# A change to a kernel

A Trainium2 kernel in raw Bass. Each change is traced through the code before it is run; then its result is given, and at the end why.

## The inputs

From the reference program:

~~~python
kernel_name = 'mk_macaron_d4_jaxref_r8_278f67'
~~~

The reference program's inputs, by name, type and shape:

~~~text
L0_attn_x: float32 [1, 2048, 128]
L0_attn_Wq: float32 [128, 1024]
L0_attn_Wk: float32 [128, 256]
L0_attn_Wv: float32 [128, 256]
L0_attn_Wconv: float32 [1536, 4]
L0_attn_Wa: float32 [128, 16]
L0_attn_Walpha: float32 [128, 16]
L0_attn_Wb: float32 [128, 4]
L0_attn_A_log: float32 [16]
L0_attn_dt_bias: float32 [16]
L0_attn_norm_w: float32 [64]
L0_attn_Wo: float32 [1024, 128]
L0_ffn_router_w: float32 [8, 128]
L0_ffn_router_b: float32 [8]
L0_ffn_expert_w: float32 [8, 128, 128]
L0_ffn_expert_b: float32 [8, 128]
L1_attn_W_in: float32 [128, 384]
L1_attn_b_in: float32 [384]
L1_attn_W_out: float32 [128, 128]
L1_attn_b_out: float32 [128]
L1_ffn_rw1: float32 [128, 128]
L1_ffn_rb1: float32 [128]
L1_ffn_rw2: float32 [128, 8]
L1_ffn_rb2: float32 [8]
L1_ffn_we1: float32 [8, 128, 512]
L1_ffn_be1: float32 [8, 512]
L1_ffn_we2: float32 [8, 512, 128]
L1_ffn_be2: float32 [8, 128]
L2_attn_guidance_trajectories: float32 [64, 128]
L2_ffn_router_gate: float32 [8, 128]
L2_ffn_w_gate: float32 [8, 512, 128]
L2_ffn_router_up: float32 [8, 128]
L2_ffn_w_up: float32 [8, 512, 128]
L2_ffn_router_down: float32 [8, 512]
L2_ffn_w_down: float32 [8, 128, 512]
L3_attn_a: float32 [128]
L3_attn_b: float32 [128]
L3_attn_w_out: float32 [128, 128]
L3_attn_b_out: float32 [128]
L3_ffn_router_w: float32 [128, 16]
L3_ffn_wg_r: float32 [16, 128, 32]
L3_ffn_wu_r: float32 [16, 128, 32]
L3_ffn_wd_r: float32 [16, 32, 128]
L3_ffn_wg_s: float32 [2, 128, 64]
L3_ffn_wu_s: float32 [2, 128, 64]
L3_ffn_wd_s: float32 [2, 64, 128]
~~~

## The kernel

This version passes the check below. Parts that the changes do not touch are left out, as marked.

~~~python
import numpy as np
import concourse.bass as bass
from concourse import mybir
from contextlib import ExitStack
F32 = mybir.dt.float32
BF16 = mybir.dt.bfloat16
ACT = mybir.ActivationFunctionType
ALU = mybir.AluOpType
AX = mybir.AxisListType
P = 128
D = 128
T = 2048
TB = 512
NB = T // TB
TPB = TB // P
LN_EPS = 1e-5
LEAD = 4
BF16_ONES = 1.0019378662109375
class Counter:
    def __init__(self, sem):
        self.sem, self.start = sem, LEAD
    def at(self, n):
        return n + (self.start + 1)
class Later:
    def __init__(self, counter, by):
        self.counter, self.by, self.sem = counter, by, counter.sem
    def at(self, n):
        return self.counter.at(n + self.by)
class Kit:
    def __init__(self, nc, stack):
        self.nc, self.stack = nc, stack
        self.counters = {n: Counter(stack.enter_context(nc.semaphore(n))) for n in COUNTERS}
        self.stage_tensors = 0
        psum = stack.enter_context(nc.psum_tensor("psum", [P, 8 * TB], F32))
        self.bank = [psum[:, b * TB:(b + 1) * TB] for b in range(8)]
        self.two_banks = [psum[:, b * TB:(b + 2) * TB] for b in (0, 2, 4, 6)]
        self.row_pair = [psum[:, b * TB:(b + 2) * TB] for b in (0, 6)]
    def sbuf(self, name, shape, dtype=F32):
        return self.stack.enter_context(self.nc.sbuf_tensor(name, shape, dtype))
    def counter(self, name):
        return self.counters[name]
# ... lines 42 to 44 left out
    def passed(self, counts):
        for name, n in counts.items():
            self.counters[name].start += n
class Carve:
    def __init__(self, region):
        self.region, self.used = region, 0
    def __call__(self, name, shape, dtype=F32):
        n = int(np.prod(shape[1:])) // (1 if dtype == F32 else 2)
        flat = self.region[0:shape[0], self.used:self.used + n]
        self.used += n
        assert self.used <= self.region.shape[1], name
# ... lines 56 to 60 left out
class Norm:
    def __init__(self, k, st, xn, left=0, apart=False, variance_bank=1, early=False, later=0):
        self.k, self.xn, self.left, self.early = k, xn, left, early
        self.bank1 = k.bank[variance_bank]
        self.square, self.sd = st("ln_square", [P, TB]), st("ln_sd", [P, P])
        self.apart = st("ln_apart", [P, TB]) if apart else None
        self.centred = Later(k.counter("ln_centred"), later)
        self.squared = Later(k.counter("ln_squared"), later)
        self.variance = Later(k.counter("ln_variance"), later)
        self.deviation = Later(k.counter("ln_deviation"), later)
        self.inverted = Later(k.counter("ln_inverted"), later)
        self.spread = Later(k.counter("ln_spread"), later)
        self.normed = Later(k.counter("ln_normed"), later)
        self.copied = k.counter("ln_copied")
# ... lines 75 to 79 left out
    def here(self, n):
        return self.xn[:, bass.ds(n * TB + self.left, TB)]
    def pe_centre(self, pe, n):
        if self.early:
            pe.wait_ge(self.copied.sem, self.copied.at(n - 1))
        else:
            pe.wait_ge(self.normed.sem, self.normed.at(n - 1))
        pe.matmul(self.k.bank[0][:, :], self.k.centre[:, :], self.k.x[:, bass.ts(n, TB)],
                  start=True, stop=True).then_inc(self.centred.sem, 1)
    def act_square(self, act, n):
        act.wait_ge(self.centred.sem, self.centred.at(n))
        act.activation(self.square[:, :], self.k.bank[0][:, :], ACT.Square).then_inc(self.squared.sem, 1)
        copy = act.activation(self.here(n) if self.apart is None else self.apart[:, :], self.k.bank[0][:, :], ACT.Copy)
# ... lines 93 to 109 left out
    def pe_spread(self, pe, n):
        pe.wait_ge(self.inverted.sem, self.inverted.at(n))
        for j in range(TPB):
            mm = pe.matmul(self.bank1[:, j * P:(j + 1) * P], self.k.ident[:, 32 * j:32 * j + 1].to_broadcast([P, P]),
                           self.sd[:, :], start=True, stop=True)
        mm.then_inc(self.spread.sem, 1)
    def dve_norm(self, dve, n, scale=None):
        dve.wait_ge(self.spread.sem, self.spread.at(n))
        here = self.here(n) if self.apart is None else self.xn[:, :]
        centred = here if self.apart is None else self.apart[:, :]
        if scale is None:
            last = dve.tensor_tensor(here, self.bank1[:, :], centred, ALU.mult)
        else:
            last = dve.scalar_tensor_tensor(here, self.bank1[:, :], scale, centred, ALU.mult, ALU.mult)
        last.then_inc(self.normed.sem, 1)
class Route:
    def __init__(self, k, st, name, experts, routers, topk, denominator, rows, bias=None, later=0):
        self.k, self.E, self.R, self.topk, self.denominator, self.bias = k, experts, routers, topk, denominator, bias
        self.rows = rows
        W = self.W = experts * routers
        G = self.G = TPB * routers
        self.logT = k.logT[name]
        self.tok = st(name + "_tok", [P, TPB, W])
        self.top = st(name + "_top", [P, G])
        self.shift = st(name + "_shift", [P, TPB, W])
        self.expo = st(name + "_expo", [P, TPB, W])
        self.score = st(name + "_score", [P, TPB, W])
        self.best = st(name + "_best", [P, G])
        self.chosen = st(name + "_chosen", [P, TPB, W])
        self.sum = st(name + "_sum", [P, 2, G])
        self.comb = st(name + "_comb", [P, TPB, W])
        self.rest = st(name + "_rest", [P, TPB, W])
        self.parts = k.parts[name]
        self.names = [name + "_" + s for s in ("logits", "logits_out", "by_token", "shifted", "exped", "weighed", "turned", "rows")]
        (self.logits, self.logits_out, self.by_token, self.shifted, self.exped, self.weighed,
         self.turned, self.rows_ready) = (Later(k.counter(s), later) for s in self.names)
    def passed(self):
        self.k.passed({n: NB for n in self.names})
    def act_logits_out(self, act, n):
        act.wait_ge(self.logits.sem, self.logits.at(n))
        src = self.k.bank[1][0:self.W, :]
        if self.bias is None:
            act.activation(self.logT[0:self.W, :], src, ACT.Copy).then_inc(self.logits_out.sem, 1)
        else:
            act.activation(self.logT[0:self.W, :], src, ACT.Identity, bias=self.bias).then_inc(self.logits_out.sem, 1)
    def pe_by_token(self, pe, n):
        pe.wait_ge(self.logits_out.sem, self.logits_out.at(n))
        for j in range(TPB):
            mm = pe.transpose(self.k.bank[1][:, j * P:(j + 1) * P], self.logT[:, j * P:(j + 1) * P],
                              self.k.ident[:, :])
# ... lines 160 to 165 left out
    def dve_choose(self, dve, n):
        k, E, G, W, g = self.k, self.E, self.G, self.W, self.by_group
# ... lines 168 to 175 left out
        dve.tensor_tensor(shift, tok, over_e(self.top[:, :]), ALU.subtract).then_inc(self.shifted.sem, 1)
# ... lines 177 to 197 left out
    def dve_weigh(self, dve, n):
        E, G, W, g = self.E, self.G, self.W, self.by_group
# ... lines 200 to 217 left out
        for part in range(3):
            dve.drain()
            dve_src = self.comb if part == 0 else self.rest
            mine3 = self.parts[:, :, part * W:(part + 1) * W]
            last = dve.tensor_copy(mine3, dve_src[:, :, :])
            if part < 2:
                dve.drain()
                dve.tensor_tensor(self.rest[:, :, :], dve_src[:, :, :], mine3, ALU.subtract)
# ... lines 226 to 229 left out
    def pe_turn_back(self, pe, n):
        pe.wait_ge(self.weighed.sem, self.weighed.at(n))
        turned = self.k.bank[1][:, 0:TB // 2].bitcast(BF16)
        for j in range(TPB):
            mm = pe.transpose(turned[:, j * P:(j + 1) * P], self.parts[:, j, :], self.k.ident_bf[:, :])
# ... lines 235 to 239 left out
class Ahead:
    def __init__(self, k, st, stage, w, loaded, xn=None, banks=(1,), later=NB, scratch=None):
        self.k, self.stage, self.w, self.loaded, self.route = k, stage, w, loaded, None
        self.xn = k.xn if xn is None else xn
        self.norm = Norm(k, st, self.xn, variance_bank=banks[0], later=NB, early=(stage == "A1"))
        self.second = Norm(k, st, self.xn, variance_bank=banks[1], later=NB) if len(banks) > 1 else None
        self.scale = w["b"] if stage == "A3" else None
        if stage == "L1":
            self.hidden = (scratch or st)("next_hidden", [P, TB])
            self.r_pre, self.r_hid = Later(k.counter("router_pre"), 0), Later(k.counter("router_hidden"), 0)
            self.route = Route(k, st, "route", 8, 1, 2, "chosen", k.rows, bias=w["rb2"], later=later)
        elif stage == "L2":
            self.route = Route(k, st, "route", 8, 2, 2, "chosen", k.rows, later=later)
        elif stage == "L3":
            self.route = Route(k, st, "wide_route", 16, 1, 2, "chosen+1e-9", k.rows, later=later)
    def pe(self, pe, step, n=0):
        if step == "centre":
            self.norm.pe_centre(pe, n)
# ... lines 258 to 261 left out
        elif self.route is None:
            return
        elif step == "hidden" and self.stage == "L1":
            pe.wait_ge(self.k.loaded, self.loaded)
# ... lines 266 to 270 left out
        elif step == "logits":
            pe.wait_ge(self.k.loaded, self.loaded)
# ... lines 273 to 279 left out
    def act(self, act, step, n=0):
# ... lines 281 to 284 left out
        elif self.route is None:
# ... lines 286 to 295 left out
    def dve(self, dve, step, n=0):
        if step == "invert":
            self.norm.dve_invert(dve, n)
        elif step == "norm":
            self.norm.dve_norm(dve, n, scale=self.scale)
        elif self.route is None:
            return
        elif step == "choose":
# ... lines 304 to 313 stand in the diff
    def block_of(n, more):
        for step in range(steps):
            main(n, step)
            if more > 0:
                route_step(n + 1, step)
            elif route_after:
                route_after(step)
            if more > 1:
                norm_step(n + 2, step)
            elif more == 1 and norm_after:
                norm_after(step)
        main(n, steps)
    with eng.Fori(0, NB - 2) as n:
        block_of(n, 2)
    block_of(NB - 2, 1)
    block_of(NB - 1, 0)
def load_meanwhile(k, block, loads):
    k.loads += len(loads)
    if loads:
        @block.sync
        def _(sp):
# ... lines 335 to 341 stand in the diff
        xn = k.xn
        rows = k.rows
        scaled = st("scaled", [P, 2, TB])
        norm = Norm(k, st, xn, variance_bank=5)
        route = Route(k, st, "route", E, 1, 1, "all", rows, bias=w["router_b"])
        spread, scale, used = (k.counter(x) for x in ("spread", "scaled", "expert_used"))
        y_ready, x_done = k.counter("y_ready"), k.counter("x_done")
        bank_y = k.bank[4]
# ... lines 350 to 355 stand in the diff
                pe.wait_ge(norm.normed.sem, norm.normed.at(n))
                pe.matmul(k.bank[1][0:E, :], w["router"], xn[:, bass.ts(n, TB)],
                          start=True, stop=True).then_inc(route.logits.sem, 1)
            def route_step(n, step):
                if step == 0:
                    logits(n)
                elif step == 1:
                    route.pe_by_token(pe, n)
                elif step == 6:
                    route.pe_turn_back(pe, n)
            def norm_step(n, step):
                if step == 0:
                    norm.pe_centre(pe, n)
                elif step == 2:
                    norm.pe_variance(pe, n)
                elif step == 5:
                    norm.pe_spread(pe, n)
# ... lines 373 to 378 left out
            def expert(n, e):
# ... lines 380 to 387 left out
                pe.matmul(bank_y[:, :], w["expert_w"][:, e, :], scaled[:, e % 2, :],
                          start=(e == 0), stop=False).then_inc(used.sem, 1)
                if e == E - 1:
                    for part in range(3):
                        mm = pe.matmul(bank_y[:, :], k.expert_b_parts[:, part, :], rows[:, bass.ts(n, TB)],
                                       start=False, stop=(part == 2))
                    mm.then_inc(y_ready.sem, 1)
            def norm_after(step):
# ... lines 396 to 402 stand in the diff
            def route_step(n, step):
                if step == 1:
                    route.act_logits_out(act, n)
                elif step == 3:
                    route.act_exp(act, n)
                elif step == 6:
                    route.act_rows(act, n)
            def norm_step(n, step):
                if step == 0:
                    norm.act_square(act, n)
                elif step == 2:
                    norm.act_deviation(act, n)
            def norm_after(step):
                ahead.act(act, {0: 'square', 2: 'deviation'}.get(step))
            def route_after(step):
                ahead.act(act, {0: 'hidden', 1: 'logits', 4: 'exp', 7: 'rows'}.get(step))
            two_ahead(act, lambda n, e: None, E, route_step, norm_step,
                      norm_after=norm_after if ahead else None, route_after=route_after if ahead else None)
        @block.vector
        def _(dve):
            def route_step(n, step):
                if step == 2:
                    route.dve_choose(dve, n)
                elif step == 3:
                    route.dve_weigh(dve, n)
            def norm_step(n, step):
                if step == 4:
                    norm.dve_invert(dve, n)
                elif step == 6:
                    norm.dve_norm(dve, n)
            def expert(n, e):
# ... lines 434 to 436 left out
                dve.wait_ge(used.sem, used.at(n * E + e - 2))
                dve.tensor_tensor(scaled[:, e % 2, :], xn[:, bass.ts(n, TB)], k.bank[2 + e % 2][:, :],
                                  ALU.mult).then_inc(scale.sem, 1)
            def add_to_x(n):
                dve.wait_ge(y_ready.sem, y_ready.at(n))
                xb = k.x[:, bass.ts(n, TB)]
                dve.scalar_tensor_tensor(xb, bank_y[:, :], 0.5, xb, ALU.mult, ALU.add).then_inc(x_done.sem, 1)
            def norm_after(step):
# ... lines 445 to 451 stand in the diff
    k.passed({"spread": NB * E, "scaled": NB * E, "expert_used": NB * E, "y_ready": NB, "x_done": NB})
def top2_silu_ffn(k, w, loads=(), begun=False, follows=None):
    nc, E, C = k.nc, 8, 4
    with ExitStack() as s:
        st = lambda name, shape, dt=F32: s.enter_context(nc.sbuf_tensor(k.fresh(name), shape, dt))
        xn = k.xn
        rows = k.rows
# ... lines 459 to 468 left out
        block = s.enter_context(nc.Block())
        load_meanwhile(k, block, loads)
        ahead = follows(k, st, later=NB) if follows else None
        @block.tensor
        def _(pe):
            def prepare(n, step):
                if step == 0:
                    norm.pe_centre(pe, n)
# ... lines 477 to 508 left out
            def expert(n, e, nxt):
# ... lines 510 to 516 left out
            for step in range(0 if begun else 8):
# ... lines 518 to 520 left out
            with pe.Fori(0, NB - 1) as n:
                for e in range(E):
                    expert(n, e, True)
                    prepare(n + 1, e)
            for e in range(E):
                expert(NB - 1, e, False)
# ... lines 527 to 534 left out
        def _(act):
# ... lines 536 to 556 left out
            def expert(n, e):
# ... lines 558 to 564 left out
            for step in range(0 if begun else 8):
                prepare(0, step)
            with act.Fori(0, NB - 1) as n:
                for e in range(E):
                    expert(n, e)
                    prepare(n + 1, e)
            for e in range(E):
                expert(NB - 1, e)
# ... lines 573 to 578 left out
        def _(dve):
# ... lines 580 to 587 left out
            def expert(n, e):
# ... lines 589 to 599 left out
            for step in range(0 if begun else 8):
                prepare(0, step)
            with dve.Fori(0, NB - 1) as n:
                for e in range(E):
                    expert(n, e)
                    prepare(n + 1, e)
            for e in range(E):
                expert(NB - 1, e)
# ... lines 608 to 618 left out
def top2_linear_ffn(k, w, loads=(), begun=False, follows=None):
    nc, E, C = k.nc, 8, 4
    with ExitStack() as s:
        st = lambda name, shape, dt=F32: s.enter_context(nc.sbuf_tensor(k.fresh(name), shape, dt))
        xn = k.xn
        rows = k.rows
        down_rows = k.down_rows
# ... lines 626 to 632 left out
        down_route = Route(k, st, "down_route", E, 1, 2, "chosen", down_rows)
# ... lines 634 to 638 left out
        block = s.enter_context(nc.Block())
        load_meanwhile(k, block, loads)
        ahead = follows(k, st, later=0, banks=(1, 2)) if follows else None
# ... lines 642 to 644 left out
        def _(pe):
            def prepare(n, step):
                if step == 0:
                    if n > 1:
                        pe.wait_ge(down_spread_out.sem, down_spread_out.at((n - 3) * E + (E - 1)))
                    norm.pe_centre(pe, n)
# ... lines 651 to 695 left out
            def down(n, e, during):
# ... lines 697 to 703 left out
                pe.matmul(k.bank[0][:, :], k.selector[E][:, e, :], down_rows[:, bass.ts(n, TB)],
# ... lines 705 to 725 left out
            for step in () if begun else (0, 1, 2, 3, 4, 7):
# ... lines 727 to 729 left out
            for n in range(NB):
# ... lines 731 to 745 left out
                for h in range(2 * C):
                    up(n, h)
                    if n == NB - 1 and ahead:
                        if h == 1:
                            pe.wait_ge(scale.sem, scale.at(NB * 2 * E - 1))
                            ahead.second.pe_centre(pe, 1)
# ... lines 752 to 767 left out
        def _(act):
# ... lines 769 to 783 left out
            if not begun:
# ... lines 785 to 828 left out
        def _(dve):
# ... lines 830 to 852 left out
            if not begun:
# ... lines 854 to 903 left out
def shared_routed_ffn(k, w, loads=(), begun=False, follows=None):
    nc, E, C = k.nc, 16, 4
    with ExitStack() as s:
        st = lambda name, shape, dt=F32: s.enter_context(nc.sbuf_tensor(k.fresh(name), shape, dt))
        xn = k.xn
        rows = k.rows
# ... lines 910 to 920 left out
        block = s.enter_context(nc.Block())
        load_meanwhile(k, block, loads)
        ahead = follows(k, st, later=0, banks=(7,)) if follows else None
        @block.tensor
        def _(pe):
            def norm_step(n, step):
                if step == 0:
                    norm.pe_centre(pe, n)
                elif step == 1:
                    norm.pe_variance(pe, n)
                elif step == 3:
                    norm.pe_spread(pe, n)
            def route_step(n, step):
                if step == 0:
                    pe.wait_ge(norm.normed.sem, norm.normed.at(n))
                    pe.matmul(k.bank[1][0:E, :], w["router"], xn[:, bass.ts(n, TB)],
                              start=True, stop=True).then_inc(route.logits.sem, 1)
                elif step == 1:
                    route.pe_by_token(pe, n)
                elif step == 3:
                    route.pe_turn_back(pe, n)
# ... lines 942 to 969 left out
            def norm_after(step):
                ahead.pe(pe, {0: 'centre', 1: 'variance', 3: 'spread'}.get(step))
            two_ahead(pe, chunk, C1, route_step, norm_step, begun=begun,
                      norm_after=norm_after if ahead else None)
        @block.scalar
        def _(act):
            def norm_step(n, step):
                if step == 0:
                    norm.act_square(act, n)
                elif step == 1:
                    norm.act_deviation(act, n)
            def route_step(n, step):
                if step == 0:
                    route.act_logits_out(act, n)
                elif step == 2:
                    route.act_exp(act, n)
                elif step == 4:
                    route.act_rows(act, n)
# ... lines 988 to 994 left out
            def norm_after(step):
                ahead.act(act, {0: 'square', 1: 'deviation'}.get(step))
            two_ahead(act, chunk, C1, route_step, norm_step, begun=begun,
                      norm_after=norm_after if ahead else None)
        @block.vector
        def _(dve):
            def norm_step(n, step):
                if step == 2:
                    norm.dve_invert(dve, n)
                elif step == 4:
                    norm.dve_norm(dve, n)
            def route_step(n, step):
                if step == 1:
                    route.dve_choose(dve, n)
                elif step == 2:
                    route.dve_weigh(dve, n)
# ... lines 1011 to 1030 left out
            def norm_after(step):
                ahead.dve(dve, {2: 'invert', 4: 'norm'}.get(step))
            two_ahead(dve, chunk, C1, route_step, norm_step, begun=begun,
                      norm_after=norm_after if ahead else None)
# ... lines 1035 to 1038 left out
def scan_attention(k, w, begun=False):
# ... lines 1040 to 1048 left out
        block = s.enter_context(nc.Block())
        @block.tensor
        def _(pe):
            def project(n):
                pe.wait_ge(scanned.sem, scanned.at(n))
                pe.wait_ge(x_done.sem, x_done.at(n - 1))
                pe.matmul(k.bank[2][:, :], w["w_out"], y[:, bass.ds(n * TB + 1, TB)],
                          start=True, stop=True).then_inc(y_ready.sem, 1)
            if not begun:
                norm.pe_centre(pe, 0)
                norm.pe_variance(pe, 0)
                norm.pe_spread(pe, 0)
            with pe.Fori(0, NB - 1) as n:
                norm.pe_centre(pe, n + 1)
                norm.pe_variance(pe, n + 1)
                norm.pe_spread(pe, n + 1)
                project(n)
            project(NB - 1)
        @block.scalar
        def _(act):
            act.activation(decay[:, :], w["a"], ACT.Tanh).then_inc(tanh_done.sem, 1)
            act.preload_act_table_set("sqrt_and_others")
            with act.Fori(1 if begun else 0, NB) as n:
                norm.act_square(act, n)
                norm.act_deviation(act, n)
        @block.vector
        def _(dve):
            dve.memset(y[:, 0:1], 0.0)
            dve.wait_ge(tanh_done.sem, tanh_done.at(0))
            if not begun:
                norm.dve_invert(dve, 0)
                norm.dve_norm(dve, 0, scale=w["b"])
            def scan(n):
                dve.drain()
                dve.tensor_tensor_scan(y[:, bass.ds(n * TB + 1, TB)], decay[:, 0:1].to_broadcast([P, TB]),
                                       driven[:, bass.ts(n, TB)], y[:, bass.ds(n * TB, 1)],
                                       ALU.mult, ALU.add).then_inc(scanned.sem, 1)
            def add_to_x(n):
                dve.wait_ge(y_ready.sem, y_ready.at(n))
                xb = k.x[:, bass.ts(n, TB)]
                dve.scalar_tensor_tensor(xb, k.bank[2][:, :], w["b_out"], xb, ALU.add,
                                         ALU.add).then_inc(x_done.sem, 1)
            with dve.Fori(0, NB - 1) as n:
                norm.dve_invert(dve, n + 1)
                scan(n)
                norm.dve_norm(dve, n + 1, scale=w["b"])
                add_to_x(n)
            scan(NB - 1)
            add_to_x(NB - 1)
    norm.passed()
    k.passed({"scan_input": 1, "scanned": NB, "y_ready": NB, "x_done": NB})
def window_attention(k, w):
    nc, G, NT = k.nc, 64, T // P
    V = P + G
    with ExitStack() as s:
# ... lines 1104 to 1124 left out
        block = s.enter_context(nc.Block())
# ... lines 1126 to 1132 left out
        def _(pe):
# ... lines 1134 to 1185 left out
            pe.matmul(k.bank[4][:, 0:G], guide_unit[:, :], k.ident[0:G, 0:G], start=True, stop=True).then_inc(guide_turn.sem, 1)
# ... lines 1187 to 1254 left out
        def _(dve):
# ... lines 1256 to 1279 left out
            def values(b):
                for t in range(TPB):
                    i = tile(b, t)
                    dve.tensor_scalar(parts[:, i, 0:P], parts[:, i, 0:P], weight[:, i:i + 1], None, ALU.mult)
                dve.wait_ge(exped.sem, exped.at(b))
                dve.reciprocal(of(total, b), of(total, b))
                dve.drain()
                dve.scalar_tensor_tensor(of(blend, b), of(total, b), 0.4, parts[:, b * TPB:(b + 1) * TPB, V], ALU.mult, ALU.mult)
                dve.drain()
                for t in range(TPB):
                    i = tile(b, t)
                    last = dve.tensor_scalar(parts[:, i, P:V], parts[:, i, P:V], blend[:, i:i + 1], None, ALU.mult)
                last.then_inc(values_ready.sem, 1)
# ... lines 1293 to 1336 left out
def softmax_attention(k, w, scratch, follows=None):
# ... lines 1338 to 1349 left out
    with ExitStack() as s:
# ... lines 1351 to 1386 left out
        kept, loaded, rows_loaded = ([k.counter(f"{x}_{b}") for b in range(2)] for x in ("qk_kept", "operands_loaded", "rows_loaded"))
# ... lines 1388 to 1396 left out
        def load_row_queries(eng, g):
            for h in range(GH):
                for qp in range(2):
                    for kp in range(2):
                        at = 32 * h + 16 * qp + 8 * kp
                        eng.dma_start(row_q[g % 2][at:at + 8, :], row_parts[qp, :, g * GH + h, :]).then_inc(rows_loaded[g % 2].sem, 16)
        with nc.Block() as block:
            @block.sync
            def _(sp):
                def store_parts(n, j):
                    sp.wait_ge(split.sem, split.at(2 * n + j))
                    for part in range(3):
                        src = parts[:, n % 2, j, part, :]
                        if j == 0:
                            sp.dma_start(q_parts[part, :, n, :, :].rearrange("d h t -> h d t"), src).then_inc(kept[n % 2].sem, 16)
# ... lines 1412 to 1425 left out
                def load_operands(g, parts):
# ... lines 1427 to 1429 left out
                    for qp in parts:
                        r = qp * 3 * HD
                        for kp in range(3):
                            sp.dma_start(q_ops[r + kp * HD:r + (kp + 1) * HD, g % 2, :, :, :].rearrange("d q h t -> d q (h t)"),
                                         q_parts[qp, :, :, heads, :].rearrange("d q h t -> d q (h t)")).then_inc(loaded[g % 2].sem, 16)
                        sp.dma_start(k_ops[r:r + 3 * HD, g % 2, :, :].rearrange("d h t -> d (h t)"),
                                     k_parts[:, :, heads, :].rearrange("k d h t -> (k d) (h t)")).then_inc(loaded[g % 2].sem, 16)
                def load_first_keys(n):
# ... lines 1438 to 1441 left out
                    for qp in range(3):
                        sp.dma_start(k_ops[qp * 3 * HD:(qp + 1) * 3 * HD, 0, :, at],
                                     k_parts[:, :, 0:GH, at].rearrange("k d h t -> (k d) h t")).then_inc(loaded[0].sem, 16)
                def load_first_queries(blocks, here):
                    for qp in range(3):
                        for kp in range(3):
                            at = (3 * qp + kp) * HD
                            sp.dma_start(q_ops[at:at + HD, 0, blocks, :, :].rearrange("d q h t -> d q (h t)"),
                                         q_parts[qp, :, blocks, 0:GH, :].rearrange("d q h t -> d q (h t)")).then_inc(here.sem, 16)
# ... lines 1451 to 1494 left out
            def _(pool):
                def split_operand(n, j):
                    pool.wait_ge(out.sem, out.at(2 * n + j))
                    part = lambda p: parts[:, n % 2, j, p, :]
# ... lines 1499 to 1504 left out
                def split_max(i):
# ... lines 1506 to 1508 left out
                    left = neg_max[:, :]
                    for part in range(3):
                        pool.tensor_copy(max_parts[:, part * n:(part + 1) * n], left)
                        pool.drain()
                        if part < 2:
                            pool.tensor_tensor(max_rest[:, :], left, max_parts[:, part * n:(part + 1) * n], ALU.subtract)
                            pool.drain()
                            left = max_rest[:, :]
                    pool.drain().then_inc(max_split.sem, 1)
                def values(g):
                    if g > 1:
                        pool.wait_ge(summed.sem, summed.at((g - 1) * QB * KT - 1))
                    bias = w["v_bias"][:, g * 32:(g + 1) * 32].rearrange("p (h d) -> p h d", d=HD)
                    for half in range(2):
                        at = slice(half * KT // 2, (half + 1) * KT // 2)
                        last = pool.tensor_tensor(v_group[g % 2][:, at, :, 0:HD],
                                                  v_all[half][:, :, g * 32:(g + 1) * 32].rearrange("p t (h d) -> p t h d", d=HD),
                                                  bias.unsqueeze(1).to_broadcast([P, KT // 2, GH, HD]), ALU.add)
                    last.then_inc(v_ready.sem, 1)
# ... lines 1528 to 1559 left out
            def _(pe):
# ... lines 1561 to 1602 left out
                def turn_max(i, before):
                    pe.wait_ge(max_split.sem, max_split.at(i))
                    pe.wait_ge(row_max.sem, row_max.at(before))
                    pe.transpose(k.bank[6][:, 0:P // 2].bitcast(BF16), max_parts[:, :],
                                 k.ident_bf[:, :]).then_inc(max_turned.sem, 1)
                def score(i, m):
                    g, kt, h, at = i // QB, m // GH, m % GH, i * TILES_OF
                    if m == 0:
                        if i == 0:
                            pe.wait_ge(loaded[0].sem, dma(loaded[0], FIRST_OPERANDS))
                        elif i == 1:
                            pe.wait_ge(queries_loaded.sem, dma(queries_loaded, 9))
                        elif i % QB == 0:
                            pe.wait_ge(loaded[g % 2].sem, dma(loaded[g % 2], OPERANDS * ((g + 1) // 2) + (FIRST_OPERANDS if g == 2 else 0)))
# ... lines 1617 to 1809 left out
CH = 128
# ... lines 1811 to 1818 left out
def project_and_convolve(k, w, scratch, by_head):
# ... lines 1820 to 1837 left out
    steps = st("steps", [P, 2, CH])
# ... lines 1839 to 2039 left out
        def _(sp):
            with sp.Fori(0, NB) as n:
                for j in range(TILES):
                    sp.wait_ge(silu.sem, silu.at(n * TILES + j))
                    sp.dma_start(scratch[bass.ts(n, TPB), :, j, :].rearrange("c p t -> p c t"),
                                 out[:, j % 4, :].rearrange("p (c t) -> p c t", t=CH)).then_inc(kept[j % 4].sem, 16)
            sp.wait_ge(dve_step.sem, dve_step.at(2))
            for rows, t in zip(by_head, (since, steps)):
                sp.dma_start(rows.rearrange("(i c) h t -> (c h) i t", i=2), t[:, :, :]).then_inc(rows_kept.sem, 16)
            for b in range(4):
                sp.wait_ge(kept[b].sem, 16 * NB * TILES // 4 + kept[b].start)
            sp.wait_ge(rows_kept.sem, 32 + rows_kept.start)
# ... lines 2052 to 2057 left out
def run_chunks(k, w, scratch, by_head):
    nc = k.nc
    G, R, HD, PAIRS = 4, 4, 64, 2
# ... lines 2061 to 2066 left out
    steps = [st(f"steps{b}", [P, G, R * CH]) for b in range(2)]
# ... lines 2068 to 2098 left out
    with nc.Block() as block:
        @block.sync
        def _(sp):
# ... lines 2102 to 2105 left out
            def load_qkv(c, b):
                sp.dma_start(qkv[b][:, :, :], scratch[bass.ds(c, 1), :, :, :].rearrange("c p j t -> p (c j) t")
                             ).then_inc(loaded.sem, 16)
# ... lines 2109 to 2117 left out
            def chunk(c, b, nxt, prev):
                if nxt:
# ... lines 2120 to 2122 left out
                    sp.wait_ge(loaded.sem, all_of(loaded, c))
# ... lines 2124 to 2132 left out
        def _(pe):
            def turn_keys(c, b):
                pe.wait_ge(loaded.sem, all_of(loaded, c))
# ... lines 2136 to 2138 left out
            def score(c, b, u, p):
                if u == 0:
                    pe.wait_ge(loaded.sem, all_of(loaded, c))
# ... lines 2142 to 2195 left out
            def turn_o(c, after_state):
                pe.wait_ge(o_scaled.sem, o_scaled.at(c))
                for p in range(PAIRS):
# ... lines 2199 to 2202 left out
                    for r in range(R):
                        mm = pe.transpose(k.bank[7 - p][:, r * CH:(r + 1) * CH], o[:, p, r, :, :].rearrange("p h f -> p (h f)"),
                                          k.ident[:, :])
# ... lines 2206 to 2280 left out
        def _(pool):
            def scale_x(c, b, u):
                for p in range(PAIRS):
                    if u == 0:
                        pool.wait_ge(since_here.sem, all_of(since_here, c, 2))
                        pool.wait_ge(loaded.sem, all_of(loaded, c))
# ... lines 2287 to 2328 left out
        def _(dve):
            def scan_decays(c, b, gs):
                dve.wait_ge(steps_here.sem, all_of(steps_here, c))
                dve.wait_ge(kd_ready.sem, kd_ready.at(c * 2 - 3))
                for g in gs:
                    dve.tensor_tensor_scan(flat(decay[b][:, g, :, :]), steps[b][:, g, :], flat(own_step[:, :, :]), 0.0,
# ... lines 2335 to 2416 left out
            def prologue():
                dve.memset(state[0][:, :, :, :, :], 0.0)
                for r in range(R):
                    dve.tensor_copy(own_step[:, r, :], k.ident[:, :])
# ... lines 2421 to 2437 left out
COUNTERS = (
# ... lines 2439 to 2448 left out
    + ["gka_" + x for x in (
        "made", "copied", "convolved", "kept_0", "kept_1", "kept_2", "kept_3", "silu", "k_squared", "haloed", "taps_ready",
        "z_made", "z_out", "sums_made", "sums_out", "act_step", "dve_step", "steps_turned", "rows_kept",
        "loaded", "steps_here", "since_here", "gates", "decay_made", "turned", "kv", "kd", "scores", "masked",
# ... lines 2453 to 2462 left out
def pieces(**a):
# ... lines 2464 to 2466 left out
    def selector(width, groups, of):
        s = np.zeros((3 * width, groups, P), f)
        for part in range(3):
            for e in range(width):
                for grp in range(groups):
                    for m in range(P):
                        if of(grp, m) == e:
                            s[part * width + e, grp, m] = 1
        return np.concatenate([s.reshape(3 * width, groups * P), np.zeros((P - 3 * width, groups * P), f)], 0)
    out = {
        "const": {
            "centre": eye - f(1 / D), "mean": np.full((P, P), 1 / D, f), "ident": eye,
# ... lines 2479 to 2482 left out
        "select": {
            "selector8": selector(8, 8, lambda g, m: g), "selector16": selector(16, 16, lambda g, m: g),
            "chunk_selector": selector(16, 4, lambda g, m: 4 * g + m // 32),
        },
        "L0": {
            "expert_w": t(a["L0_ffn_expert_w"], 2, 0, 1).reshape(D, -1),
            "router": a["L0_ffn_router_w"].T, "router_b": a["L0_ffn_router_b"][:, None],
            "expert_b": np.concatenate([a["L0_ffn_expert_b"]] * 3 + [np.zeros((P - 24, D), f)], 0),
        },
        "L1": {
# ... lines 2493 to 2495 left out
            "be2": a["L1_ffn_be2"].T,
# ... lines 2497 to 2499 left out
        "L2": {
            "router_gate_up": np.concatenate([a["L2_ffn_router_gate"].T, a["L2_ffn_router_up"].T], 1),
# ... lines 2502 to 2512 left out
        "A3": {
            "w_out": a["L3_attn_w_out"].T, "a": a["L3_attn_a"][:, None], "b": a["L3_attn_b"][:, None],
# ... lines 2515 to 2529 left out
        "A1": {
            "qk": a["L1_attn_W_in"][:, 0:256],
            "qk_bias": a["L1_attn_b_in"][0:256].reshape(2, P).T,
            "row_k": np.repeat(a["L1_attn_W_in"][:, 128:160].reshape(D, 4, 1, 8), 4, 2).reshape(D, P),
            "row_q": np.repeat(a["L1_attn_W_in"][:, 0:32].reshape(D, 4, 1, 8), 4, 2).reshape(D, P),
            "row_bias": np.stack([np.repeat(a["L1_attn_b_in"][at:at + 32].reshape(4, 1, 8), 4, 1).reshape(P) for at in (128, 0)], 1),
            "row_less": np.stack([np.tile(np.repeat(np.array(rest, f), 8), 4) for rest in ((0, -1, 0, -1), (0, 0, -1, -1))], 1),
# ... lines 2537 to 2542 left out
        "A2": {
            "guide_rows": a["L2_attn_guidance_trajectories"],
            "step": eye - np.eye(P, k=1, dtype=f), "step_over": -np.eye(P, k=1 - P, dtype=f),
            "band": np.array([[band_weight(t - j) for t in range(P)] for j in range(P)], f),
            "band_over": np.array([[band_weight(t + P - j) for t in range(P)] for j in range(P)], f),
            "band_first": np.array([[first_weight(t, j) if t < WIN else band_weight(t - j) for t in range(P)]
# ... lines 2549 to 2557 left out
def packed(group):
    where, at = {}, 0
    for name, p in group.items():
        where[name] = (p.shape[0], at, at + p.shape[1])
        at += p.shape[1]
    whole = np.zeros((P, at), np.float32)
    for name, p in group.items():
        rows, a, b = where[name]
        whole[0:rows, a:b] = p
    return whole, where
STAGES = (
    ("L0", ("A0", "conv_rows")), ("A0", ()), ("L0", ("L1", "A1")),
# ... lines 2570 to 2573 left out
def build(nc, dram, where, x_in, x_out, stages=STAGES):
    with ExitStack() as stack:
        k = Kit(nc, stack)
        resident = {g: k.sbuf("w_" + g, list(dram[g].shape)) for g in ("const", "L0")}
        width = {g: dram[g].shape[1] for g in dram}
        first = k.sbuf("w_A0_or_L3_A3", [P, max(width["A0"], width["L3"] + width["A3"])])
        k.first = first
        second = k.sbuf("w_gates_or_A1_or_A2", [P, max(NCH * GATES, width["A1"], width["A2"])])
        resident.update(A0=first[:, 0:width["A0"]], L3=first[:, 0:width["L3"]],
                        A3=first[:, width["L3"]:width["L3"] + width["A3"]],
                        A1=second[:, 0:width["A1"]], A2=second[:, 0:width["A2"]])
        big = k.sbuf("big", [P, 24576])
        resident["L2"] = big[:, 0:dram["L2"].shape[1]]
        resident["L1"] = big[:, 12500:12500 + dram["L1"].shape[1]]
        def piece(group, name):
            rows, a, b = where[group][name]
            t = resident[group]
            return t[0:rows, a:b]
        k.big_scaled = big[:, 12500:12500 + 16 * TB].rearrange("p (i t) -> p i t", t=TB)
        k.big_low = big[:, 0:12500]
        resident["conv_rows"] = big[:, 20000:20000 + 2048]
        k.conv_rows = resident["conv_rows"].rearrange("p (q i c) -> p q i c", q=4, i=4)
# ... lines 2596 to 2600 left out
        k.x = k.sbuf("x", [P, T])
        k.xn = k.sbuf("xn", [P, T])
        k.centre, k.mean, k.ident, k.ln_eps = (piece("const", n) for n in ("centre", "mean", "ident", "ln_eps"))
        k.descending = {E: piece("const", f"descending{E}") for E in (8, 16)}
        k.ident_bf = k.sbuf("ident_bf", [P, P], BF16)
        sel8 = k.sbuf("selector8_bf", [P, 8 * P], BF16)
        sel16 = k.sbuf("selector16_bf", [P, 16 * P], BF16)
        selc = k.sbuf("chunk_selector_bf", [P, 4 * P], BF16)
        k.selector = {8: sel8[:, :].rearrange("r (e m) -> r e m", m=P), 16: sel16[:, :].rearrange("r (e m) -> r e m", m=P)}
        k.chunk_selector = selc[:, :].rearrange("r (e m) -> r e m", m=P)
        k.rows = k.sbuf("rows", [P, T], BF16)
        k.down_rows = k.sbuf("down_rows", [P, T], BF16)
        k.logT = {n: k.sbuf(n + "_logT", [P, TB]) for n in ("route", "down_route", "wide_route")}
        k.parts = {n: k.sbuf(n + "_parts", [P, TPB, P], BF16) for n in k.logT}
# ... lines 2615 to 2657 stand in the diff
        L1["we1"] = L1["we1"].rearrange("d (e c h) -> d e c h", c=4, h=P)
        L1["we2"] = L1["we2"].rearrange("h (e c d) -> h e c d", c=4, d=D)
        L2 = {n: piece("L2", n) for n in where["L2"]}
        L2["gate"] = L2["gate"].rearrange("d (e c h) -> d e c h", c=4, h=P)
        L2["up"] = L2["up"].rearrange("d (e c h) -> d e c h", c=4, h=P)
        L2["down"] = L2["down"].rearrange("h (e c d) -> h e c d", c=4, d=D)
        L2["router_down"] = L2["router_down"].rearrange("h (c e) -> h c e", e=8)
        L3 = {n: piece("L3", n) for n in where["L3"]}
        for n in ("gate", "up", "down"):
            L3[n] = L3[n].rearrange("d (c h) -> d c h", h=P)
        A0 = {n: piece("A0", n) for n in where["A0"]}
# ... lines 2669 to 2672 left out
        A1 = {n: piece("A1", n) for n in where["A1"]}
        A1["qk"] = A1["qk"].rearrange("d (j c) -> d j c", j=2)
        scratch = (nc.dram_tensor("q_parts", [3, 8, NB, 16, TB], BF16).ap(), nc.dram_tensor("k_parts", [3, 8, 16, T], BF16).ap(),
                   nc.dram_tensor("row_parts", [2, 8, 16, T], BF16).ap(),
                   nc.dram_tensor("inverse_rows", [4, TB], F32).ap())
        A3 = {n: piece("A3", n) for n in where["A3"]}
        A2 = {n: piece("A2", n) for n in where["A2"]}
        load = lambda *groups: [(resident[g][:, :], dram[g]) for g in groups]
        weights = {"L0": L0, "A0": A0, "L1": L1, "A1": A1, "L2": L2, "A2": A2, "L3": L3, "A3": A3}
        normed_to = {"A1": k.xn[:, :], "A3": k.big_upper[:, 0:T]}
        def next_one(name):
            return lambda kit, st, **more: Ahead(kit, st, name, weights[name], 16 * kit.loads, xn=normed_to.get(name), **more)
        begun = False
        for i, (name, groups) in enumerate(stages):
            loads = load(*groups)
            after = stages[i + 1][0] if i + 1 < len(stages) else None
# ... lines 2689 to 2695 stand in the diff
                top2_silu_ffn(k, L1, loads, begun, follows)
            elif name == "A1":
                softmax_attention(k, A1, scratch, follows)
            elif name == "L2":
                top2_linear_ffn(k, L2, loads, begun, follows)
            elif name == "A2":
                window_attention(k, A2)
            elif name == "L3":
                shared_routed_ffn(k, L3, loads, begun, follows)
            elif name == "A3":
                scan_attention(k, A3, begun)
            begun = follows is not None
        with nc.Block() as block:
            @block.sync
            def _(sp):
                sp.dma_start(x_out, k.x[:, :]).then_inc(stored, 16)
                sp.wait_ge(stored, 16)
def kernel(**inputs):
    import concourse.bacc as _bacc
    from concourse.bass_utils import run_bass_kernel_spmd as _run
    x = np.ascontiguousarray(inputs["L0_attn_x"][0].T)
# ... lines 2717 to 2720 left out
    out = nc.dram_tensor("out_0_dram", [P, T], F32, kind="ExternalOutput").ap()
    build(nc, {g: args["in_" + g] for g in groups}, {g: where for g, (_, where) in groups.items()}, args["in_x"], out)
    r = _run(nc, [arrays], core_ids=[0])
    return np.ascontiguousarray(r.results[0]["out_0_dram"].T)[None]
~~~

## The check

Each version is built for the chip and then run in the instruction-level simulator with its race detector on. The run must end, and the outputs must be finite and agree with the reference within bounds. A version can fail by a data race, a semaphore race, a deadlock, NaN or inf, wrong values, a read of memory that it has not written, or a refusal by the build. The simulator fills memory that was never written with NaN and refuses most reads of bytes that still belong to an earlier tile. The race detector takes semaphore waits and drains, with what follows from them, as order. Queue order serves between TensorE's matmuls and transposes, except in the row-tile case below; on another engine it does not order a compute instruction's write after an earlier compute instruction's read, whatever the distance. It also counts as data races, when nothing orders them, two engines on one PSUM bank and 32-partition quadrant, reads included; two matmuls from different row tiles of one tiling mode into one bank and quadrant; and two Pool instructions in which different Q7 cores both read or both write the same 16 partitions, the cores being counted from each operand's start partition. A wait on an engine's compute instruction covers its earlier compute instructions. Most reads of SBUF or PSUM bytes last written under another tensor's name are refused, padding included.

## Change 1, to the kernel above

~~~diff
--- before.py
+++ after.py
@@ -304,10 +304,44 @@
             self.route.dve_choose(dve, 0)
         elif step == "weigh":
             self.route.dve_weigh(dve, 0)
-def two_ahead(eng, main, steps, route_step, norm_step, begun=False, norm_after=None, route_after=None):
+class Opening:
+    def __init__(self, k, here, weights_here, x_here, select_here, select, where, expert_b, bias_rest, casts):
+        self.k, self.here, self.weights_here, self.x_here, self.select_here = k, here, weights_here, x_here, select_here
+        self.select, self.where, self.expert_b, self.bias_rest, self.casts = select, where, expert_b, bias_rest, casts
+    def pe_centre(self, pe, n):
+        if n == 0:
+            pe.wait_ge(self.here, 32)
+        else:
+            pe.wait_ge(self.x_here, 16)
+    def pe_logits(self, pe):
+        pe.wait_ge(self.weights_here, 16)
+    def cast(self, eng, name):
+        rows, a, b = self.where[name]
+        eng.tensor_copy(self.casts[name][:, :], self.select[0:rows, a:b])
+    def dve(self, dve):
+        k, left = self.k, self.expert_b
+        dve.wait_ge(self.weights_here, 16)
+        for part in range(3):
+            dve.tensor_copy(k.expert_b_parts[:, part, :], left)
+            dve.drain()
+            if part < 2:
+                dve.tensor_tensor(self.bias_rest[:, :], left, k.expert_b_parts[:, part, :], ALU.subtract)
+                dve.drain()
+                left = self.bias_rest[:, :]
+        dve.tensor_copy(k.ident_bf[:, :], k.ident)
+        dve.wait_ge(self.select_here, 16)
+        self.cast(dve, "selector8")
+        dve.drain()
+    def pool(self, pool):
+        pool.wait_ge(self.select_here, 16)
+        self.cast(pool, "selector16")
+        self.cast(pool, "chunk_selector")
+def two_ahead(eng, main, steps, route_step, norm_step, begun=False, norm_after=None, route_after=None, between=None):
     if not begun:
         for step in range(steps):
             norm_step(0, step)
+        if between:
+            between()
         for step in range(steps):
             route_step(0, step)
             norm_step(1, step)
@@ -335,7 +369,7 @@
             for region, array in loads:
                 sp.dma_start(region, array).then_inc(k.loaded, 16)
             sp.wait_ge(k.loaded, 16 * k.loads)
-def top1_ffn(k, w, loads=(), follows=None):
+def top1_ffn(k, w, loads=(), follows=None, opening=None):
     nc, E = k.nc, 8
     with ExitStack() as s:
         st = lambda name, shape, dt=F32: s.enter_context(nc.sbuf_tensor(k.fresh(name), shape, dt))
@@ -350,6 +384,10 @@
         block = s.enter_context(nc.Block())
         load_meanwhile(k, block, loads)
         ahead = follows(k, st, later=NB, banks=(5,)) if follows else None
+        if opening:
+            @block.gpsimd
+            def _(pool):
+                opening.pool(pool)
         @block.tensor
         def _(pe):
             def logits(n):
@@ -396,7 +434,18 @@
                 ahead.pe(pe, {0: 'centre', 2: 'variance', 5: 'spread'}.get(step))
             def route_after(step):
                 ahead.pe(pe, {0: 'hidden', 1: 'logits', 2: 'by_token', 7: 'turn'}.get(step))
-            two_ahead(pe, expert, E, route_step, norm_step,
+            def first(n, step):
+                if opening and step == 0:
+                    opening.pe_centre(pe, n)
+                norm_step(n, step)
+            if opening:
+                for step in range(E):
+                    first(0, step)
+                opening.pe_logits(pe)
+                for step in range(E):
+                    route_step(0, step)
+                    first(1, step)
+            two_ahead(pe, expert, E, route_step, norm_step, begun=opening is not None,
                       norm_after=norm_after if ahead else None, route_after=route_after if ahead else None)
         @block.scalar
         def _(act):
@@ -445,7 +494,7 @@
                 ahead.dve(dve, {4: 'invert', 6: 'norm'}.get(step))
             def route_after(step):
                 ahead.dve(dve, {3: 'choose', 5: 'weigh'}.get(step))
-            two_ahead(dve, expert, E, route_step, norm_step,
+            two_ahead(dve, expert, E, route_step, norm_step, between=(lambda: opening.dve(dve)) if opening else None,
                       norm_after=norm_after if ahead else None, route_after=route_after if ahead else None)
     norm.passed()
     route.passed()
@@ -2615,43 +2664,41 @@
         k.expert_b_parts = k.sbuf("expert_b_parts", [P, 3, D], BF16)
         bias_rest = k.sbuf("bias_rest", [P, D])
         k.loaded = stack.enter_context(nc.semaphore("loaded"))
-        k.loads = 4
-        cast = stack.enter_context(nc.semaphore("constants_cast"))
+        k.loads = 0
+        here, weights_here, x_here, select_here = (stack.enter_context(nc.semaphore(n)) for n in (
+            "first_here", "first_weights_here", "x_here", "select_here"))
         stored = stack.enter_context(nc.semaphore("stored"))
         select = big[:, 12500:12500 + dram["select"].shape[1]]
+        def lead(eng, part):
+            for name in list(k.counters)[part::4]:
+                eng.sem_inc(k.counters[name].sem, LEAD)
         with nc.Block() as block:
             @block.sync
             def _(sp):
-                for region, array in ((k.x[:, :], x_in), *((resident[g][:, :], dram[g]) for g in ("const", "L0")),
-                                      (select, dram["select"])):
-                    sp.dma_start(region, array).then_inc(k.loaded, 16)
-                for name in k.counters:
-                    sp.sem_inc(k.counters[name].sem, LEAD)
-                sp.wait_ge(k.loaded, 16 * k.loads)
+                sp.dma_start(resident["const"][:, :], dram["const"]).then_inc(here, 16)
+                sp.dma_start(k.x[:, 0:TB], x_in[:, 0:TB]).then_inc(here, 16)
+                sp.dma_start(resident["L0"][:, :], dram["L0"]).then_inc(weights_here, 16)
+                sp.dma_start(k.x[:, TB:T], x_in[:, TB:T]).then_inc(x_here, 16)
+                sp.dma_start(select, dram["select"]).then_inc(select_here, 16)
+                lead(sp, 0)
             @block.gpsimd
             def _(pool):
-                for t in (k.rows, k.down_rows, *k.logT.values()):
+                for t in k.logT.values():
                     pool.memset(t[:, :], 0.0)
                 for t in k.parts.values():
                     pool.memset(t[:, :, :], 0.0)
                 pool.drain()
+            @block.tensor
+            def _(pe):
+                lead(pe, 1)
+            @block.scalar
+            def _(act):
+                lead(act, 2)
             @block.vector
             def _(dve):
-                dve.wait_ge(k.loaded, 16 * k.loads)
-                left = piece("L0", "expert_b")
-                for part in range(3):
-                    dve.tensor_copy(k.expert_b_parts[:, part, :], left)
-                    dve.drain()
-                    if part < 2:
-                        dve.tensor_tensor(bias_rest[:, :], left, k.expert_b_parts[:, part, :], ALU.subtract)
-                        dve.drain()
-                        left = bias_rest[:, :]
-                dve.tensor_copy(k.ident_bf[:, :], k.ident)
-                for name, t in (("selector8", sel8), ("selector16", sel16), ("chunk_selector", selc)):
-                    rows, a, b = where["select"][name]
-                    dve.tensor_copy(t[:, :], select[0:rows, a:b])
-                dve.drain().then_inc(cast, 1)
-                dve.wait_ge(cast, 1)
+                lead(dve, 3)
+        opening = Opening(k, here, weights_here, x_here, select_here, select, where["select"], piece("L0", "expert_b"), bias_rest,
+                          {"selector8": sel8, "selector16": sel16, "chunk_selector": selc})
         L0 = {n: piece("L0", n) for n in where["L0"]}
         L0["expert_w"] = L0["expert_w"].rearrange("d (e o) -> d e o", o=D)
         L1 = {n: piece("L1", n) for n in where["L1"]}
@@ -2689,7 +2736,7 @@
             hosts = {"L0": ("L1",), "L1": ("A1", "L2"), "A1": ("L1",), "L2": ("L3",), "L3": ("A3",)}
             follows = next_one(after) if after in hosts.get(name, ()) else None
             if name == "L0":
-                top1_ffn(k, L0, loads, follows)
+                top1_ffn(k, L0, loads, follows, opening if i == 0 else None)
             elif name == "A0":
                 gated_kernel_attention(k, A0, scratch0, by_head0)
             elif name == "L1":
~~~

### Trace

**Step 1. The hunks in order.**
- Hunk 1 adds `Opening` and gives `two_ahead` a `between` call. It touches `expert_b_parts`, `bias_rest`, `ident_bf` and the three selector tensors.
- Hunk 2 gives `top1_ffn` an `opening` argument.
- Hunk 3 adds a Pool body to the L0 block.
- Hunk 4 unrolls PE's start by hand and passes `begun=True` for PE.
- Hunk 5 passes `between` on DVE.
- Hunk 6 rewrites the start block. `k.loads` goes from 4 to 0. Four semaphores replace `constants_cast`. LEAD increments are shared by SP, PE, ACT and DVE. The `rows` and `down_rows` memsets go. The DMA waits go.
- Hunk 7 passes `opening` at stage 0 only.

**Step 2. LEAD increments.** The slices `list(k.counters)[part::4]` for parts 0, 1, 2 and 3 cover every counter exactly once, each by 4. A first wait such as `normed.at(-1)` is -1+5 = 4, so it passes on LEAD alone. All increments lie inside the first Block, and all counter waits lie in later Blocks. Does a Block's end order them? The final store reads `k.x` on SP with no wait on `x_done`, directly after a block ending in `add_to_x(NB - 1)` on DVE, so the kernel relies on the Block's end for completed work across engines. The increments gain the same order.

**Step 3. DMAs left in flight past the first Block.** Five transfers are issued with no wait on SP. `here` takes two, total 32; `weights_here`, `x_here` and `select_here` take one each, total 16. The Trainium skill states that an intermediate value of a DMA semaphore does not tell which bytes have landed, and that only the full count does. The waits are `here` ≥ 32 and the others ≥ 16, all full totals. No threshold can be met by a partial mixture.

**Step 4. Readers of "const" and x block 0.** PE's `first(0, 0)` waits for `here` 32, then runs `pe_centre`, reading `k.centre` and `x[:, 0:512]`. ACT's square waits on `centred`, so ACT sits behind PE. `pe_spread` and the by-token transpose on PE read ident, and the uses of mean and ln_eps belong to the variance, deviation and inversion chain. Its bodies are in lines left out, but they work on data that starts from that first matmul. DVE's `tensor_copy(k.ident_bf[:, :], k.ident)` has no wait on `here`. Is it ordered? Before `between`, DVE ran `dve_norm(0)`, which waits for `spread.at(0)` = 5. PE's spread matmul increments that, and PE had already waited for `here`. The order follows by transitivity.

**Step 5. The rest of x.** `x[:, 512:2048]` lands under `x_here`. PE waits for it in `first(1, 0)` before centring block 1. Centres of blocks 2 and 3 come later on PE. DVE's `add_to_x(n)` reads and writes `x` after `y_ready.at(n)`. For n = 0 that y comes from PE after both waits; for n = 3 likewise. The DVE write is therefore ordered after the DMA write.

**Step 6. L0 weights.** The router matmul of block 0 comes after `opening.pe_logits(pe)` with `weights_here` 16. ACT's `bias=self.bias` read follows the wait on `logits`, which that matmul increments. `expert_w` is read later on PE. DVE waits for `weights_here` itself before reading `expert_b`.

**Step 7. PE's unrolled start against the other engines.** PE runs norm 0 for 8 steps, then `route_step(0, s)` with `first(1, s)`. `two_ahead` with `begun=True` skips exactly that part, and then enters the loop. DVE and ACT keep `begun` false and run the same sequence, DVE with `between` inserted after norm 0. Can DVE's insert hold PE for ever? It waits only on DMAs already issued by SP, which depend on nothing. PE's early by-token work needs ACT only; its turn-back waits on `weighed`, which DVE reaches after `between`. No cycle forms.

**Step 8. DVE's casts and their readers.** The split runs copy, drain, subtract into `bias_rest`, drain, for parts 0 and 1. Part 2 only copies and drains. In part 1 the subtract is elementwise in place. Then come `ident_bf`, `selector8` and a drain. PE reads `ident_bf` in `pe_turn_back`, after `weighed.at(0)`; DVE increments that in `dve_weigh(0)`, after the drain. `selector8` and `expert_b_parts` serve the expert work that follows the rows, which come from that turn-back. All three are written, and completed, before their readers.

**Step 9. Pool's casts.** Pool waits for `select_here` and converts fp32 to BF16 in SBUF, legal for it. The source is `big[:, 12500:16084]` (1024 + 2048 + 512 = 3584 columns). The stage's own loads are `A0` into `first` and `conv_rows` into `big[:, 20000:22048]`, so nothing overwrites the source. The two casts write different tensors, each from partition 0. No drain ends the Pool body; the readers of `selector16` and `chunk_selector` belong to later Blocks, covered by the order in step 2. DVE and Pool both only read `select`.

**Step 10. `k.loads = 0`.** The first `load_meanwhile` adds 2 and waits for 32; `loaded` now receives only those DMAs, so 32 is their sum. `next_one` passes `16 * kit.loads` after the addition. The old four transfers no longer touch `loaded`, so the thresholds match.

**Step 11. The removed memsets of `rows` and `down_rows`.** The y matmul reads `rows[:, bass.ts(n, TB)]`, all 128 partitions. Zero weights in rows 24 to 127 would not neutralise NaN. What writes rows 24 to 127? `pe_turn_back` transposes `self.parts[:, j, :]`, 128 columns wide, into `turned` on 128 partitions. `parts` still gets its memset, so columns beyond 3W are zero and the transposed block is defined everywhere. The copy into `rows` is in lines left out. The full-width transpose and the kept memset point to a copy of all partitions. This stays the weakest point, not proven by a printed line. `logT`, written only on `0:W` and transposed whole, keeps its memset.

**Step 12. Resources and names.** Four semaphores replace one, a net growth of three; the printed lines do not give the full count. SBUF does not grow. `ALU` is global, `casts` holds the three tensors, and `expert_b` is 128 rows by construction. `opening` is None for the later L0 stage, leaving its path as before.

**Step 13. Weighing.** No printed line shows an unordered access, a partial DMA count or a cycle. The riskiest access is the full-height read of `rows` without its memset. The line that best closes it is the 128-wide `pe.transpose(... self.parts[:, j, :] ...)` fed by the retained `parts` memset, given a full-height copy in the hidden lines. Next is the direct read of `k.ident` on DVE, closed by the `spread` wait. The forecast is a pass.

Verdict before the run: it passes the check (chance of passing: 83 in 100).

### Result

The version passed the check. It also gave the right result on a Trainium2 chip.

## Why change 1 passed

A near version failed with a semaphore race:

~~~text
SemaphoreRace: Pool (I-247) waits for semaphore $250 loaded >= 16, which can be met by SP (I-56) (incremented it to 16) and also by SP (I-242) (incremented it to 48): on hardware the wait may pass after either.
~~~

From that version to this one:

~~~diff
--- before.py
+++ after.py
@@ -306,6 +306,6 @@
             self.route.dve_weigh(dve, 0)
 class Opening:
-    def __init__(self, k, here, weights_here, x_here, select, where, expert_b, bias_rest, casts):
-        self.k, self.here, self.weights_here, self.x_here = k, here, weights_here, x_here
+    def __init__(self, k, here, weights_here, x_here, select_here, select, where, expert_b, bias_rest, casts):
+        self.k, self.here, self.weights_here, self.x_here, self.select_here = k, here, weights_here, x_here, select_here
         self.select, self.where, self.expert_b, self.bias_rest, self.casts = select, where, expert_b, bias_rest, casts
     def pe_centre(self, pe, n):
@@ -330,9 +330,9 @@
                 left = self.bias_rest[:, :]
         dve.tensor_copy(k.ident_bf[:, :], k.ident)
-        dve.wait_ge(k.loaded, 16)
+        dve.wait_ge(self.select_here, 16)
         self.cast(dve, "selector8")
         dve.drain()
     def pool(self, pool):
-        pool.wait_ge(self.k.loaded, 16)
+        pool.wait_ge(self.select_here, 16)
         self.cast(pool, "selector16")
         self.cast(pool, "chunk_selector")
@@ -2665,6 +2665,7 @@
         bias_rest = k.sbuf("bias_rest", [P, D])
         k.loaded = stack.enter_context(nc.semaphore("loaded"))
-        k.loads = 1
-        here, weights_here, x_here = (stack.enter_context(nc.semaphore(n)) for n in ("first_here", "first_weights_here", "x_here"))
+        k.loads = 0
+        here, weights_here, x_here, select_here = (stack.enter_context(nc.semaphore(n)) for n in (
+            "first_here", "first_weights_here", "x_here", "select_here"))
         stored = stack.enter_context(nc.semaphore("stored"))
         select = big[:, 12500:12500 + dram["select"].shape[1]]
@@ -2679,5 +2680,5 @@
                 sp.dma_start(resident["L0"][:, :], dram["L0"]).then_inc(weights_here, 16)
                 sp.dma_start(k.x[:, TB:T], x_in[:, TB:T]).then_inc(x_here, 16)
-                sp.dma_start(select, dram["select"]).then_inc(k.loaded, 16)
+                sp.dma_start(select, dram["select"]).then_inc(select_here, 16)
                 lead(sp, 0)
             @block.gpsimd
@@ -2697,5 +2698,5 @@
             def _(dve):
                 lead(dve, 3)
-        opening = Opening(k, here, weights_here, x_here, select, where["select"], piece("L0", "expert_b"), bias_rest,
+        opening = Opening(k, here, weights_here, x_here, select_here, select, where["select"], piece("L0", "expert_b"), bias_rest,
                           {"selector8": sel8, "selector16": sel16, "chunk_selector": selc})
         L0 = {n: piece("L0", n) for n in where["L0"]}
~~~

The riskiest spot is the `select` transfer. No start-block engine waits for it any more, so it can still be in flight when the L0 block's `load_meanwhile` issues its own DMAs on `k.loaded`. The line that keeps it right is `sp.dma_start(select, dram["select"]).then_inc(select_here, 16)`, with `wait_ge(self.select_here, 16)` on DVE and Pool. Only that DMA raises `select_here`, so 16 means `select` has landed.

The near version used `.then_inc(k.loaded, 16)`, `k.loads = 1` and waits for `k.loaded` ≥ 16. Stage 0 adds two loads (`A0`, `conv_rows`), so `loaded` stands at 3 × 16 = 48 after them; later stages add more. The message says that Pool's wait for `loaded >= 16` can be met by SP I-56, to 16, or by SP I-242, to 48. Likely I-56 is the `select` DMA and I-242 the last stage load. DVE's wait had the same form.

The deciding rule comes from the message. The Trainium skill's DMA page gives the ground: engines finish independently, so another in-flight DMA's increments can fill the count before the data has landed. The original kernel also put `select` on `k.loaded`, but waited there for 16 * 4 = 64 inside the start block, before any other load was issued.

With `k.loads = 0`, `loaded` receives just the two stage loads in stage 0 and is awaited there at 32.

The trace in hindsight. The forecast was right. Steps 3 and 10 decided it: every new wait asks for the full total of its own semaphore, and `loaded` at 32 counts only the two stage loads. They did not spell out that `select`, if left on `loaded`, would share it with those loads. Step 11 rested on left-out lines for the copy into `rows`, and did not follow `down_rows`, which lost its memset too. The pass settles in the simulator that neither gives a read of unwritten memory in this kernel; the right chip result is stated separately. Step 9 placed the readers of `selector16` and `chunk_selector` in later Blocks without a printed line; the pass leaves no race there.

To carry over. When a start-up DMA is left in flight past its block, list every other DMA on the same semaphore that is ordered neither after the wait on it nor after the start-up DMA's own increments; unless the wait asks for the total of all of them, the transfer needs its own semaphore.
